# GELU feed-forward with an expert column block, then masked attention pooling

A Trainium2 kernel in raw Bass, and a series of changes to it. Each change is traced through the code, then its result is given.

A first body handles batch 0, a `Fori` loop runs batches 1 to 3 and a tail finishes the pooling of the last batch. The Tensor engine forms fc1 by seven block products per pair of hidden blocks, the first pair of batch 0 excepted, and accumulates fc2 in the four `yb` banks, while matrix operands are split into high and low parts, the high part mostly on the Scalar engine and the low part on the Vector engine. Residual sum, attention scores, masked softmax and pooling are interleaved as numbered jobs with the products: the residual sums and scores of a batch's first half with its own fc2 products, the rest with the products of the next batch. Jobs rotate through PSUM banks: `job_done` tells a reader that a bank is filled and `bank_read` that it was read. Other order between engines comes from counting semaphores such as `fc2_done`, `gelu_done`, `hslo`, `ysum` and `chain`, the last with `NCHAIN` increments per batch.

## The inputs

The reference program's inputs, by name, type and shape:

~~~text
x: float32 [4, 1024, 512]
itok_B_0_15: int32 [4]
itok_B_0_2: int32 [4]
L0_cond_fc1_w: float32 [2048, 512]
L0_cond_fc1_b: float32 [2048]
L0_cond_fc2_w: float32 [384, 2048]
L0_cond_fc2_b: float32 [384]
L0_cond_experts_w: float32 [16, 128, 2048]
L0_cond_experts_b: float32 [16, 128]
L1_cond_W1: float32 [512, 128]
L1_cond_b1: float32 [128]
L1_cond_v: float32 [128]
~~~

## The kernel

This version passes the check below. Parts that the changes do not touch are left out, as marked.

~~~python
import concourse.bass as bass
from concourse import mybir
from contextlib import ExitStack
NB, SEQ, D = 4, 1024, 512
HID, SHARED, PART = 2048, 384, 128
A = 128
P = 128
TT = 512
HC, DC, OC = HID // P, D // P, D // P
CH = SEQ // P
CT = TT // P
NEG = -1.0e30
GROUPS = 4
OUTS = 4
BC = CH // 2
TRI = slice(0, P)
CROSS = slice(P, P + CH)
SEEN = slice(P + CH, P + 2 * CH)
CNT = slice(P + 2 * CH, P + 3 * CH)
NS, NP_, NC = P + 3 * CH, P + 3 * CH + 1, P + 3 * CH + 2
MW = P + 3 * CH + 4
R_FC1, R_FC2, R_B1, R_V, R_EXP = 0, HC, HC + SHARED // P, HC + SHARED // P + 1, HC + SHARED // P + 2
NFIX, NBR = R_EXP, R_EXP + NB
PAIRS = HC // 2
KH = DC // 2
W = KH * P
A11, A12, S3, A22, S1, S2, S4 = range(7)
B11, B21, B22, T1, T2, T3, T4 = range(7)
BLOCKS = 7
P1, P5, P6, P3, P7, P2, P4 = range(7)
W_OF = {P1: A11, P5: S1, P6: S2, P3: S4, P7: S3, P2: A12, P4: A22}
X_OF = {P1: B11, P5: T1, P6: T2, P3: B22, P7: T3, P2: B21, P4: T4}
X_USER = {x: p for p, x in X_OF.items()}
IN_A = (P1, P6, P7, P4)
W_GROUPS = [(0, 1, P1), (4, 7, P3), (1, 2, P2), (2, 4, P4)]
GROUP_OF = {P1: 0, P5: 1, P6: 1, P3: 1, P7: 3, P2: 2, P4: 3}
X_SPLITS = [B11, T1, B22, T3, T2, B21, T4]
X_TILE = {B11: 0, B21: 2, B22: 3, T1: 0, T3: 1, T2: 3, T4: 2}
X_BLOCK_ROWS = [(0, 0), (0, 1), (1, 0), (1, 1)]
HEAD_SPLITS = [(x, k) for x in (B11, B21, B22, T1, T2, T3, T4) for k in range(KH)]
X_SUMS = [T1, T3, T2, T4]
NX = BLOCKS * KH
A21, B12 = S3, T1
PLAIN = [(A11, B11, 0), (A21, B11, 1), (A11, B12, 2), (A21, B12, 3), (A12, B21, 0), (A22, B21, 1), (A12, B22, 2), (A22, B22, 3)]
PLAIN_W = [A11, A21, A12, A22]
UNITS = 2 * HC
W2R = 4
HSR = 3
BANK = {"xn", "attn", "score", "stats", "bc", "sums", "sums1", "den", "pool"}
POST_P = {(0, 2): [("ysum", oc) for oc in range(OC)], (1, 0): [("x1", oc) for oc in range(OC)], (1, 1): [("attn",)],
          (1, 2): [("xn", 0), ("xn", 1)], (2, 0): [("score",), ("xn", 2)], (2, 1): [("xn", 3), ("stats",)],
          (2, 2): [("bc", 0)], (3, 0): [("bc", 1), ("expE",), ("expPW", 0)], (3, 1): [("sums",), ("sums1",)],
          (4, 0): [("expPW", 1)], (4, 1): [("den", 0, CH), ("pool", 0)], (4, 2): [("pool", 1)],
          (5, 0): [("pool", 2), ("pool", 3)], (5, 1): [("pool", 4)], (5, 2): [("pool", 5)], (6, 0): [("pool", 6)],
          (6, 1): [("pool", 7)]}
POST_U = {1: [("ysum", oc) for oc in range(OC)], 2: [("x1", 0)], 3: [("x1", 1)], 4: [("x1", 2)], 5: [("x1", 3)],
          6: [("attn",)], 7: [("xn", 0)], 8: [("xn", 1)], 9: [("xn", 2)], 10: [("xn", 3)], 11: [("score",)]}
PREP_U = {0: [("xc", 0), ("xs", 0)], 2: [("xc", 1), ("xs", 1)], 3: [("xc", 2)], 4: [("xc", 3), ("xs", 2)],
          5: [("xc", 4), ("xc", 5)], 6: [("xs", 3)], 7: [("xc", 6)], 8: [("xc", 7), ("xs", 4)], 9: [("xc", 8), ("xs", 5)],
          10: [("xc", 9)], 11: [("xc", 10), ("xs", 6)], 12: [("xc", 11), ("xc", 12)], 13: [("xs", 7)], 14: [("xc", 13)]}
EX_P = [(0, 0), (0, 1), (1, 1), (1, 2)]
EX_FIRST = [(2, 1), (3, 1), (4, 1), (5, 1)]
FIRST_P = {(6, 0): [("W1",)]}
X_LOADS = {5: ((0, 1), 3, 2), 7: ((3,), 4, 3), 8: ((2,), 6, 3)}
TAIL_ORDER = [("ysum", oc) for oc in range(OC)] + [("x1", oc) for oc in range(OC)] + [
    ("attn",), ("xn", 0), ("score",), ("xn", 1), ("xn", 2), ("stats",), ("xn", 3), ("expE",), ("bc", 0), ("bc", 1),
    ("expPW", 0), ("expPW", 1), ("sums",), ("sums1",), ("den", 0, BC)] + [("pool", c) for c in range(BC)] + [
    ("den", BC, CH)] + [("pool", c) for c in range(BC, CH)]
TAIL_ACT = [("x1", oc) for oc in range(OC)] + [
    ("attn",), ("xn", 0), ("xn", 1), ("xn", 2), ("expE",), ("xn", 3), ("expPW", 0), ("expPW", 1), ("sums",), ("sums1",)]
TAIL_DVE = [("ysum", 0), ("ysum", 1), ("x1", 0), ("ysum", 2), ("x1", 1), ("ysum", 3), ("x1", 2), ("x1", 3), ("xn", 0),
            ("score",), ("stats",), ("xn", 1), ("expE",), ("xn", 2), ("xn", 3), ("bc", 0), ("bc", 1),
            ("expPW", 0), ("expPW", 1), ("sums",), ("sums1",), ("den", 0, BC)] + [("pool", c) for c in range(BC)] + [
            ("den", BC, CH)] + [("pool", c) for c in range(BC, CH)]
def body(kind):
    rows, job = {}, 0
    def numbered(tasks):
        nonlocal job
        out = []
        for task in tasks:
            out.append((task, job))
            job += task[0] in BANK
        return out
    if kind == "tail":
        rows["p", 0, 0] = numbered(TAIL_ORDER)
        return rows, job
    for p in range(PAIRS):
        for k in range(3):
            own = (POST_P if kind == "loop" else FIRST_P).get((p, k), [])
            ex = EX_P if kind == "loop" else EX_FIRST
            rows["p", p, k] = numbered([("ex", i) for i, place in enumerate(ex) if place == (p, k)] + own)
    for u in range(HC):
        rows["u", u, 0] = numbered(POST_U.get(u, []) + PREP_U.get(u, []))
    return rows, job
FIRST, J0 = body("first")
LOOP, J = body("loop")
TAIL, _ = body("tail")
BODIES = {"first": FIRST, "loop": LOOP, "tail": TAIL}
JB, JB_TAIL = 2, 8
assert J % JB == 0 and (J0 + (NB - 1) * J) % JB == 0
def job_of(kind, b, pos):
    return pos if kind == "first" else b * J + (J0 - J + pos)
def bank_of(kind, pos):
    return pos % JB_TAIL if kind == "tail" else (pos if kind == "first" else J0 + pos) % JB
def bank_turn(kind, b, pos):
    if kind == "tail":
        return pos // JB_TAIL + ((J0 + (NB - 1) * J) // JB if pos % JB_TAIL < JB else 0)
    return pos // JB if kind == "first" else b * (J // JB) + ((J0 + pos) // JB - J // JB)
def at(kind, place, task):
    return next(pos for (where, _, _), tasks in BODIES[kind].items() for k, pos in tasks if where == place and k == task)
def w2_turn(kind, b, n):
    mine = n // W2R + 1
    return mine - HC // W2R if kind == "first" else b * (UNITS // W2R) + (mine - HC // W2R)
def hs_before(b, n):
    return (b, n - HSR) if n >= HSR else (b, {0: -2, 1: -1, 2: -3}[n])
def build(nc, x, tok_e, tok_t, fc1_w, fc2_w, exp_w, exp_b, W1, biases, out):
    f32, f32r, i32 = mybir.dt.float32, mybir.dt.float32r, mybir.dt.int32
    ALU, ACT, AX = mybir.AluOpType, mybir.ActivationFunctionType, mybir.AxisListType
    ctx = ExitStack()
    with ctx:
        begins = {}
        def sb(name, shape, dt=f32):
            begins[name] = (nc.sbuf_base + 31) // 32 * 32
            return ctx.enter_context(nc.sbuf_tensor(name, shape, dt))
        def over(host, name, tiles):
            return nc.alloc_sbuf_tensor_at(name, [P, tiles, TT], f32, offset=begins[host])
        def pb(name):
            return ctx.enter_context(nc.psum_tensor(name, [P, 512], f32))
        def sem(name):
            return ctx.enter_context(nc.semaphore(name))
        w1s = nc.dram_tensor("w1s", (PAIRS, P, BLOCKS, 2, W), f32, kind="Internal").ap()
        w2s = nc.dram_tensor("w2s", (HC, P, 2, SHARED), f32, kind="Internal").ap()
        exs = nc.dram_tensor("exs", (NB + 1, HC, P, 2, PART), f32, kind="Internal").ap()
# ... lines 134 to 153 left out
        TM = sb("TM", [P, MW])
# ... lines 155 to 161 left out
        DG = sb("DG", [CH, CH])
# ... lines 163 to 178 left out
        w2raw = [xnhf[:, i, :] for i in range(4)]
        b12h, b12l = xnl[:, 0:2, :], xnl[:, 2:4, :]
        W1raw = xnlf[:, 0, :]
        xhead = [hst[:, 8 + i, :] for i in range(4)]
        xfull, last_rows = hst[:, 0:CH, :], hst[:, CH:2 * CH, :]
        th = [gb[:, 0, :], exth[:, 1, :]]
        x1h, x1l = [xnh[:, :CT, :], xnh[:, CT:, :]], [xnl[:, :CT, :], xnl[:, CT:, :]]
        yb = [pb(f"y{i}") for i in range(OC)]
        hA, hF = pb("hA"), pb("hF")
        jb = [pb(f"j{i}") for i in range(JB)] + [hA, hF] + yb
        hp = [hA, hF, jb[0], jb[1]]
        xr_in, xhead_in = [sem(f"xr_in{i}") for i in range(4)], [sem(f"xhead_in{i}") for i in range(4)]
        xres_in = [sem(f"xres_in{i}") for i in range(OC)]
        w1raw_in, w2raw_in = [sem(f"w1raw_in{i}") for i in range(2)], [sem(f"w2raw_in{i}") for i in range(4)]
        w1_in, w1_out = [sem(f"w1_in{g}") for g in range(4)], [sem(f"w1_out{g}") for g in range(4)]
        w2_in, w2_out = [sem(f"w2_in{i}") for i in range(W2R)], [sem(f"w2_out{i}") for i in range(W2R)]
        ex_in, ex_out = sem("ex_in"), [sem(f"ex_out{i}") for i in range(2)]
        bias_in, expb_in, W1_in, type_in = sem("bias_in"), sem("expb_in"), sem("W1_in"), sem("type_in")
        out_put = [sem(f"out_put{i}") for i in range(OUTS)]
# ... lines 198 to 210 left out
        b12hi, b12lo, plain_in = sem("b12hi"), sem("b12lo"), sem("plain_in")
        ysum, x1hi, x1lo = sem("ysum"), sem("x1hi"), sem("x1lo")
        chain = sem("chain")
        exp_done = sem("exp_done")
        passed = sem("passed")
        Ehi, Elo = sem("Ehi"), sem("Elo")
        PWhi, Plo, Wlo = sem("PWhi"), sem("Plo"), sem("Wlo")
        sumhi = sem("sumhi")
        rd_done, row_sum, xfull_done = sem("rd_done"), sem("row_sum"), sem("xfull_done")
        NCHAIN, DIAG, EF = 10, 2, 4
        def wait(eng, s, value):
            if not (isinstance(value, int) and value <= 0):
                eng.wait_ge(s, value)
        def wait_used(eng, kind, b, pos):
            eng.wait_ge(bank_read[bank_of(kind, pos)], bank_turn(kind, b, pos) + 1)
        def gate(eng, s, value):
            wait(eng, s, value)
            eng.sem_inc(passed, 1)
        def run(eng, part):
            part("first", 0)
            with eng.Fori(1, NB) as b:
                part("loop", b)
            part("tail", NB)
        def half_of(place, b):
            return (0, b * 2) if place == "u" else (1, b * 2 + (-1))
        def products(b, p, i):
            return b * (PAIRS * 7) + (p * 7 + i + 1)
        def steps(b, p, per, more):
            return b * (PAIRS * per) + (p * per + more)
        def stage(b, p, more):
            return b * (PAIRS * 3) + (p * 3 + more - 3)
# ... lines 242 to 253 left out
        def _(sp):
# ... lines 255 to 313 left out
            def first_step(p, e, e1):
# ... lines 315 to 344 left out
                if p == PAIRS - 1:
                    load_x(0, 0, 3)
                    load_x(0, 0, 2)
                    for n in (12, 13):
                        sp.wait_ge(fc2_done, units(0, n, OC, OC))
                        sp.wait_ge(w2_out[n % W2R], 32 * (n // W2R + 1))
                        load_w2(0, n + 4)
# ... lines 352 to 406 left out
            def part(kind, b):
                if kind != "first":
                    sp.dma_start(ty[:, :], batch_of(tok_t, b - 1).rearrange("(o n) -> o n", o=1).to_broadcast([P, 1])
                                 ).then_inc(type_in, 16)
                if kind == "tail":
                    put_rows(kind, b, TAIL["p", 0, 0])
                    return
                e1 = expert_of((b + 1) % NB)
                for p in range(PAIRS):
                    if kind == "first":
                        first_step(p, e, e1)
                    else:
                        loop_step(b, p, e1)
                second_half(kind, b)
            def load_x_head(j, k):
                i, t = X_BLOCK_ROWS[j]
                to, done = (xr, xr_in) if k == 0 else (xhead, xhead_in)
                sp.dma_start(to[j], x_rows(0, i * KH + k, t)).then_inc(done[j], 16)
            def load_plain(m):
                sp.dma_start(w1raw[0][:, m:m + 3:2, :], fc1_w[:, 0:2, m * W:(m + 1) * W]).then_inc(w1raw_in[0] if m else plain_in, 16)
# ... lines 427 to 450 left out
        def _(pool):
            counted = [0]
            def link(ins):
                counted[0] += 1
                ins.then_inc(gstep, 1)
                pool.wait_ge(gstep, counted[0])
            def mark(ap, coef, count, cm, base=0, equal=False, fill=NEG):
                k = 1 if equal else -1
                return nc.gpsimd.affine_select(
# ... lines 460 to 473 left out
            link(nc.gpsimd.memset(ident[:, :], 0.0))
            mark(ident[:, :], -1, P, 1, equal=True, fill=1.0).then_inc(const_done, 1)
            link(nc.gpsimd.memset(ones8[:, :], 1.0))
            link(nc.gpsimd.memset(ones2[:, :].bitcast(f32), 1.0))
# ... lines 478 to 518 left out
            def part(kind, b):
                if kind == "first":
                    return
                made = [0]
                def then(ins):
                    made[0] += 1
                    ins.then_inc(gstep, 1)
                    gate(pool, gstep, b * per_mask + (before_masks - per_mask + made[0]))
                gate(pool, type_in, b * 16)
                then(nc.gpsimd.tensor_copy(tyf[:, 0:1], ty[:, :]))
                then(nc.gpsimd.tensor_scalar(tyf[:, 1:2], tyf[:, 0:1], 0.0, None, ALU.is_equal))
                then(nc.gpsimd.tensor_scalar(tyf[:, 2:3], tyf[:, 0:1], 1.0, None, ALU.is_equal))
                then(nc.gpsimd.tensor_tensor(tyf[:, 3:4], tyf[:, 1:2], tyf[:, 2:3], ALU.add))
                then(nc.gpsimd.tensor_scalar(tyf[:, 3:4], tyf[:, 3:4], -1.0, 1.0, ALU.mult, ALU.add))
                then(nc.gpsimd.tensor_scalar(kt[:, :], KS[:, :], tyf[:, 2:3], None, ALU.mult))
                then(nc.gpsimd.tensor_scalar(TM[:, :], KP[:, :], tyf[:, 1:2], None, ALU.mult))
                then(nc.gpsimd.tensor_tensor(TM[:, :], TM[:, :], kt[:, :], ALU.add))
                then(nc.gpsimd.tensor_scalar(kt[:, :], KC[:, :], tyf[:, 3:4], None, ALU.mult))
                then(nc.gpsimd.tensor_tensor(TM[:, :], TM[:, :], kt[:, :], ALU.add))
                nc.gpsimd.tensor_tensor(TM[:, :], TM[:, :], K0[:, :], ALU.add).then_inc(mask_done, 1)
                if kind == "tail":
                    pool.wait_ge(hslo, units(NB - 1, HC + CH))
                    for c in range(CH):
                        if c >= CT:
                            wait_used(pool, kind, b, at(kind, "p", ("xn", c % CT)))
                        nc.gpsimd.tensor_tensor(xfull[:, c, :], xnh[:, c, :].bitcast(f32), xnl[:, c, :].bitcast(f32),
                                                ALU.add).then_inc(xfull_done, 1)
                    return
                for p in range(PAIRS):
                    for k in range(3):
                        for task, pos in LOOP["p", p, k]:
                            if task[0] == "pool":
                                c = task[1]
                                wait_used(pool, kind, b, pos)
                                nc.gpsimd.tensor_tensor(oo[:, c % OUTS, :], oo[:, c % OUTS, :], xnl[:, c, :].bitcast(f32),
                                                        ALU.add).then_inc(row_sum, 1)
            run(pool, part)
        @block.tensor
        def _(pe):
# ... lines 558 to 561 left out
            def product(kind, b, p, i):
# ... lines 563 to 567 left out
                if i == P1:
                    wait(pe, gelu_done, steps(b, p, 4, 0))
                elif i == P5:
                    wait(pe, add_done, stage(b, p, 0))
# ... lines 572 to 595 left out
            def fc2(kind, b, n, oc):
                own = n if n >= 0 else UNITS + n
                s, slot, hslot = own % HC, own % W2R, own % HSR
                if oc == 0:
                    pe.wait_ge(hslo, units(b, n, 1, 1))
                    if kind == "first" and n < HC:
                        pe.wait_ge(w2lo, n + 1)
                    elif n >= 0:
                        pe.wait_ge(w2_in[slot], w2_turn(kind, b, n) * 32)
                    else:
                        pe.wait_ge(w2_in[slot], w2_turn("loop", b - 1, own) * 32)
                if s == 0:
                    wait(pe, ysum, (b * 2 + own // HC) * OC + (oc + 1 - OC))
                w = slice(oc * P, (oc + 1) * P)
                three(yb[oc][:, :], w2c[:, slot, 0, w], w2c[:, slot, 1, w], hs[:, hslot, 0, :], hs[:, hslot, 1, :],
                      s == 0, s == HC - 1).then_inc(fc2_done, 1)
            def job(kind, b, place, task, pos):
                if task[0] not in BANK:
# ... lines 614 to 617 left out
                if task[0] == "xn":
                    c = task[1]
                    if kind == "first" and c == 0:
                        pe.wait_ge(const_done, 1)
                    pe.wait_ge(ysum, T * OC + OC)
                    for i in range(OC):
                        last = nc.tensor.transpose(bank[:, i * P:(i + 1) * P], x1T[:, i, c * P:(c + 1) * P], ident[:, :])
                elif task[0] == "attn":
                    if kind == "first":
                        pe.wait_ge(W1lo, 1)
                    for dc in range(DC):
                        pe.wait_ge(x1lo, T * OC + (dc + 1))
                        last = three(bank[:, :], W1h[:, dc, :], W1l[:, dc, :], x1h[t][:, dc, :], x1l[t][:, dc, :],
                                     dc == 0, dc == DC - 1)
                elif task[0] == "score":
                    wait_used(pe, kind, b, at(kind, place, ("attn",)))
                    if kind == "first":
                        pe.wait_ge(vz_done, 1)
# ... lines 636 to 638 left out
                elif task[0] == "stats":
                    pe.wait_ge(chain, b * NCHAIN + (DIAG - NCHAIN))
                    nc.tensor.matmul(bank[:, CH:2 * CH], ones8[:, :], DG[:, :], start=True, stop=True)
                    nc.tensor.transpose(bank[:, 0:CH], s8[:, :], ident[0:CH, 0:CH])
                    last = nc.tensor.matmul(bank[:, 2 * CH:2 * CH + 1], rep[:, :, :].rearrange("c g k -> c (g k)"),
                                            F8[:, P:P + 1], start=True, stop=True)
                elif task[0] == "bc":
                    pe.wait_ge(chain, b * NCHAIN)
                    for i in range(CT):
                        c = task[1] * CT + i
                        last = nc.tensor.matmul(bank[:, i * P:(i + 1) * P], ident[0:CH, c:c + 1].to_broadcast([CH, P]),
                                                m8[:, :], start=True, stop=True)
                elif task[0] == "sums":
                    pe.wait_ge(Elo, b)
                    wait_used(pe, kind, b, at(kind, place, ("xn", CT - 1)))
                    for c in range(CH):
                        nc.tensor.matmul(bank[:, :], E4[:, c, :], xnh[:, c, :], start=(c == 0), stop=False)
# ... lines 656 to 659 left out
                elif task[0] == "den":
                    _, c0, c1 = task
                    pe.wait_ge(Plo, b * 2 + (c1 // BC - 2))
                    pe.wait_ge(Wlo, b * 2 + (c1 // BC - 2))
                    wait_used(pe, kind, b, at(kind, place, ("sums1",)))
                    for c in range(c0, c1):
                        two = bank[:, 2 * c:2 * c + 2]
# ... lines 667 to 674 left out
            def step(kind, b, p):
                def group(i):
                    fc2(kind, b, 2 * p - 2 + i // OC, i % OC)
                def jobs(k):
                    for task, pos in BODIES[kind]["p", p, k]:
                        job(kind, b, "p", task, pos)
                if kind == "first" and p == 0:
                    plain_pair()
                    return
                product(kind, b, p, P1)
                product(kind, b, p, P5)
                group(0)
                product(kind, b, p, P6)
                group(1)
                jobs(0)
                product(kind, b, p, P3)
                group(2)
                product(kind, b, p, P7)
                group(3)
                jobs(1)
                product(kind, b, p, P2)
                group(4)
                product(kind, b, p, P4)
                for i in (5, 6, 7):
                    group(i)
                jobs(2)
            def part(kind, b):
                if kind == "tail":
                    for oc in range(OC):
                        for n in (-2, -1):
                            fc2(kind, b, n, oc)
                    for task, pos in TAIL["p", 0, 0]:
                        job(kind, b, "p", task, pos)
                    return
                for p in range(PAIRS):
                    step(kind, b, p)
                for u in range(HC):
                    for oc in range(OC):
                        fc2(kind, b, HC - 2 + u, oc)
                    for task, pos in BODIES[kind]["u", u, 0]:
                        job(kind, b, "u", task, pos)
            run(pe, part)
        @block.scalar
        def _(act):
# ... lines 719 to 736 left out
            def split_w2(n):
                slot = n % W2R
                act.wait_ge(w2raw_in[n % 4], 32 * (n // 4 + 1))
                if n >= W2R:
                    act.wait_ge(fc2_done, units(0, n - W2R, OC, OC))
                    act.wait_ge(w2_out[slot], 32 * (n // W2R))
                hi(w2c[:, slot, 0, :], w2raw[n % 4]).then_inc(w2hi, 1)
            def snap(kind, b, p, i):
                bank, to, order = {P1: (hA, gb[:, 0, :], 1), P5: (hF, hst[:, 2 * p + 1, :], 2), P6: (hA, hst[:, 2 * p, :], 3)}[i]
                if i == P1:
                    if p > 0:
                        act.wait_ge(hslo, units(b, 2 * p - 2, 1, 1))
                    elif kind == "loop":
                        act.wait_ge(job_done, job_of("loop", b - 1, at("loop", "u", ("score",))) + 1)
                elif kind == "loop":
                    act.wait_ge(hslo, units(b, 2 * p - HC + (i == P5), 1, 1))
# ... lines 753 to 755 left out
                hi(to, bank[:, :]).then_inc(snap_done, 1)
            def gelu(b, p, order):
                m = 2 * p + (order in (2, 4))
                tile = {1: hst[:, 2 * p, :], 2: hst[:, 2 * p + 1, :], 3: gb[:, 0, :], 4: gb[:, 1, :]}[order]
                if order < 4:
                    act.wait_ge(add_done, stage(b, p, order))
                else:
                    act.wait_ge(fc1_done, products(b, p, P4))
                    wait(act, hslo, units(b, 2 * p, 1, 0))
                nc.scalar.activation(tile, hA[:, :] if order == 4 else tile, ACT.Gelu, bias=bcol[:, R_FC1 + m:R_FC1 + m + 1]
                                     ).then_inc(gelu_done, 1)
            def gelu_plain(m):
                tile, done = [(gb[:, 0, :], 4), (gb[:, 1, :], 5), (hst[:, 0, :], 6), (hst[:, 1, :], 7)][m]
                act.wait_ge(fc1_done, done)
                nc.scalar.activation(tile, hp[m][:, :], ACT.Gelu, bias=bcol[:, R_FC1 + m % 2:R_FC1 + m % 2 + 1]
                                     ).then_inc(gelu_done, 1)
            def split_h(b, n, order=None):
                s = n % HC
                if n < HC:
                    tile = gb[:, s % 2, :]
                    act.wait_ge(gelu_done, steps(b, s // 2, 4, order or 3 + s % 2))
                else:
                    tile = hst[:, s, :]
                    act.wait_ge(gelu_done, steps(b, s // 2, 4, 1 + s % 2))
                before, m = hs_before(b, n)
                wait(act, fc2_done, units(before, m, OC, OC))
                hi(hs[:, n % HSR, 0, :], tile).then_inc(hshi, 1)
            def task_part(kind, b, place, task, pos):
                t, T = half_of(place, b)
                bank = jb[bank_of(kind, pos)]
                if task[0] in ("xn", "attn", "sums", "sums1"):
                    act.wait_ge(job_done, job_of(kind, b, pos) + 1)
                if task[0] == "xc":
                    k, x_ = task[1] // BLOCKS, X_SPLITS[task[1] % BLOCKS]
                    if x_ in (B11, B21, B22):
                        act.wait_ge(xr_in[X_TILE[x_]], b * 32 + (32 + 16 * k))
                    else:
                        act.wait_ge(xsum, sums_of_x(b, 4 * k + X_SUMS.index(x_)))
                    act.wait_ge(fc1_done, products(b, PAIRS - 1, X_USER[x_]))
                    hi(xch[:, x_, k, :], xr[X_TILE[x_]]).then_inc(xhi, 1)
                elif task[0] == "ex":
                    k = task[1]
                    act.wait_ge(ex_in, b * 64 + 16 * (k + 1))
                    if k == 0:
                        act.wait_ge(xlo, splits_of_x(b, NX - 1))
                    wait(act, ex_out[k % 2], b * 64 + 32 * (k // 2))
                    hi(Ph[:, 4 * (k % 2):4 * (k % 2) + 4, :].rearrange("p c n -> p (c n)"), exr).then_inc(exhi, 1)
                elif task[0] == "W1":
                    act.wait_ge(W1_in, 16)
                    hi(W1h[:, :, :].rearrange("p c a -> p (c a)"), W1raw).then_inc(W1hi, 1)
                elif task[0] == "x1":
                    oc = task[1]
                    act.wait_ge(ysum, T * OC + (oc + 1))
                    if oc == 0 and kind == "first":
                        act.wait_ge(w2lo, HC)
                    if oc == 0 and kind == "loop" and place == "u":
                        wait_used(act, kind, b, at(kind, "p", ("pool", CH - 1)))
                    hi(x1h[t][:, oc, :], x1T[:, oc, :]).then_inc(x1hi, 1)
                elif task[0] == "xn":
                    hi(xnh[:, t * CT + task[1], :], bank[:, :]).then_inc(xnhi, 1)
                elif task[0] == "attn":
                    if t == 0:
                        act.wait_ge(hslo, units(b, HC - 2, 1, 1))
                    nc.scalar.activation(th[t], bank[:, :], ACT.Tanh, bias=bcol[:, R_B1:R_B1 + 1]
                                         ).then_inc(bank_read[bank_of(kind, pos)], 1)
                elif task[0] == "expE":
                    act.wait_ge(chain, b * NCHAIN + (EF - NCHAIN))
                    nc.scalar.activation(Ef[:, :], Ef[:, :], ACT.Exp).then_inc(exp_done, 1)
                elif task[0] == "expPW":
                    h = task[1]
                    wait_used(act, kind, b, at(kind, place, ("bc", h)))
                    half, cs = slice(h * TT, (h + 1) * TT), slice(h * BC, (h + 1) * BC)
                    for tile in (Pf, Wf):
                        nc.scalar.activation(tile[:, half], tile[:, half], ACT.Exp).then_inc(exp_done, 1)
                    act.wait_ge(ex_out[h], b * 64 if kind == "tail" else b * 64 + 64)
                    act.wait_ge(exlo, b * 4 if kind == "tail" else b * 4 + 4)
                    for i, (part_, full) in enumerate(((Ph, Pf), (Ws, Wf))):
                        act.wait_ge(exp_done, b * 5 + (2 * h + i - 3))
                        hi(part_[:, cs, :].rearrange("p c n -> p (c n)"), full[:, half]).then_inc(PWhi, 1)
                elif task[0] == "sums":
                    hi(Bs[:, :], bank[:, :]).then_inc(sumhi, 1)
                elif task[0] == "sums1":
                    hi(B1s[:, :], bank[:, 0:2]).then_inc(sumhi, 1)
            def step(kind, b, p):
                def tasks(k):
                    for task, pos in BODIES[kind]["p", p, k]:
                        task_part(kind, b, "p", task, pos)
                if kind == "first" and p == 0:
                    return
                early = kind == "first" and p == 1
                snap(kind, b, p, P1)
                snap(kind, b, p, P5)
                if early:
                    split_head(T3, 0)
                    split_head(T3, 1)
                    split_w1(1, 2)
                    split_w1(1, 3)
                elif kind == "first":
                    split_w1(p + 1, 0)
                    split_w2(2 * p)
                snap(kind, b, p, P6)
                if early:
                    split_head(T4, 0)
                    split_head(T4, 1)
                    split_h(b, 1)
                    split_w2(1)
                    split_w1(p + 1, 0)
                    split_w2(2 * p)
                tasks(0)
                if kind == "first":
                    split_w1(p + 1, 1)
                gelu(b, p, 1)
                gelu(b, p, 2)
                if kind == "first":
                    split_w2(2 * p + 1)
                tasks(1)
                gelu(b, p, 3)
                split_h(b, 2 * p)
                gelu(b, p, 4)
                split_h(b, 2 * p + 1)
                if kind == "first":
                    split_w1(p + 1, 2)
                    split_w1(p + 1, 3)
                tasks(2)
            def part(kind, b):
                if kind == "tail":
                    for task in TAIL_ACT:
                        task_part(kind, b, "p", task, at("tail", "p", task))
                    return
                for p in range(PAIRS):
                    step(kind, b, p)
                for u in range(HC):
                    split_h(b, HC + u)
                    for task, pos in BODIES[kind]["u", u, 0]:
                        task_part(kind, b, "u", task, pos)
            def split_head(x_, k):
                src, landed = (xr, xr_in) if k == 0 else (xhead, xhead_in)
                if x_ in (B11, B21, B22):
                    act.wait_ge(landed[X_TILE[x_]], 16)
                else:
                    act.wait_ge(hsum, X_SUMS.index(x_) * KH + k + 1)
                hi(xch[:, x_, k, :], src[X_TILE[x_]]).then_inc(xhi, 1)
# ... lines 898 to 914 left out
            split_head(T1, 1)
            split_w1(1, 0)
            split_w1(1, 1)
            act.wait_ge(bias_in, 16)
            gelu_plain(0)
            split_w2(0)
            split_head(T2, 0)
            split_head(T2, 1)
            gelu_plain(1)
            split_h(0, 0, 1)
            gelu_plain(2)
            gelu_plain(3)
            run(act, part)
        @block.vector
        def _(dve):
            def lo(out_, in_, hi_):
                return nc.vector.tensor_tensor(out_, in_, hi_.bitcast(f32), ALU.subtract)
            def task_part(kind, b, place, task, pos):
                t, T = half_of(place, b)
                bk = bank_of(kind, pos)
                bank, used = jb[bk], bank_read[bk]
                if task[0] in ("score", "stats", "bc", "den", "pool"):
                    dve.wait_ge(job_done, job_of(kind, b, pos) + 1)
# ... lines 938 to 949 left out
                elif task[0] == "W1":
# ... lines 951 to 955 left out
                    diagonal = vz[:, :, :].rearrange("p c n -> p (c n)")
                    nc.vector.tensor_copy(diagonal[:, ::CH + 1], bcol[:, R_V:R_V + 1].to_broadcast([P, CH])
                                          ).then_inc(vz_done, 1)
                elif task[0] == "ysum":
                    oc = task[1]
                    bias = (bcol[:, R_FC2 + oc:R_FC2 + oc + 1] if oc < OC - 1 else
                            bcol[:, bass.ds(b + (R_EXP + (0 if place == "u" else -1)), 1)])
                    if kind == "first":
                        dve.wait_ge(expb_in, 16 * NB)
                    dve.wait_ge(xres_in[oc], T * 16 + 16)
                    done = (HC - 2) * OC + 2 * oc + 2 if kind == "tail" else (HC - 1) * OC + oc + 1
                    dve.wait_ge(fc2_done, T * (HC * OC) + done)
                    nc.vector.scalar_tensor_tensor(x1T[:, oc, :], yb[oc][:, :], bias, x1T[:, oc, :],
                                                   ALU.add, ALU.add).then_inc(ysum, 1)
                elif task[0] == "x1":
                    oc = task[1]
                    dve.wait_ge(x1hi, T * OC + (oc + 1))
                    if oc == 0 and kind == "loop" and place == "u":
                        dve.wait_ge(row_sum, b * CH)
                    lo(x1l[t][:, oc, :], x1T[:, oc, :], x1h[t][:, oc, :]).then_inc(x1lo, 1)
                elif task[0] == "xn":
                    c = t * CT + task[1]
                    dve.wait_ge(xnhi, T * CT + (task[1] + 1))
                    lo(xnl[:, c, :], bank[:, :], xnh[:, c, :]).then_inc(used, 1)
                elif task[0] == "score":
                    if t == 0:
                        nc.vector.tensor_copy(s8a[:, :], bank[0:CH, 0:P]).then_inc(used, 1)
                    else:
                        nc.vector.tensor_tensor(s8[:, :], bank[0:CH, 0:P], s8a[:, :], ALU.add).then_inc(used, 1)
                        wait_used(dve, kind, b, pos)
                        maxima(b)
                elif task[0] == "stats":
                    nc.vector.tensor_copy(st[:, :], bank[:, 0:2 * CH + 1]).then_inc(used, 1)
                    dve.wait_ge(mask_done, b)
                    wait_used(dve, kind, b, pos)
# ... lines 991 to 1029 left out
                elif task[0] == "den":
                    cs = slice(task[1], task[2])
                    nc.vector.tensor_tensor(rd[:, cs], bank[:, 2 * task[1]:2 * task[2]].rearrange("p (c k) -> p c k", k=2)[:, :, 0],
                                            TM[:, CNT][:, cs], ALU.mult).then_inc(used, 1)
                    wait_used(dve, kind, b, pos)
                    nc.vector.reciprocal(rd[:, cs], rd[:, cs]).then_inc(rd_done, 1)
                elif task[0] == "pool":
                    c = task[1]
                    if c >= OUTS and kind != "tail":
                        dve.wait_ge(out_put[c % OUTS], b * (16 * CH // OUTS) + 16 * (c // OUTS - CH // OUTS))
                    if c == 0 or kind == "tail" and c == BC:
                        dve.wait_ge(rd_done, b + c // BC)
                    if kind == "tail":
                        dve.wait_ge(xfull_done, c + 1)
                        nc.vector.scalar_tensor_tensor(last_rows[:, c, :], bank[:, :], rd[:, c:c + 1], xfull[:, c, :],
                                                       ALU.mult, ALU.add).then_inc(used, 1)
                        return
                    nc.vector.scalar_tensor_tensor(oo[:, c % OUTS, :], bank[:, :], rd[:, c:c + 1], xnh[:, c, :].bitcast(f32),
                                                   ALU.mult, ALU.add).then_inc(used, 1)
            def sum_of_x(b, k, x_):
                to, a, c = {T1: (0, 1, 0), T3: (1, 3, 1), T2: (3, 3, 0), T4: (2, 2, 3)}[x_]
                split_before = {T1: B11, T2: B22, T4: B21}.get(x_)
                if x_ in (T1, T3):
                    dve.wait_ge(xr_in[a], b * 32 + (32 + 16 * k))
                if split_before is not None:
                    dve.wait_ge(xlo, splits_of_x(b + 1, k * BLOCKS + X_SPLITS.index(split_before)))
                wait(dve, xsum, sums_of_x(b, 4 * k + X_SUMS.index(x_) - 1))
                nc.vector.tensor_tensor(xr[to], xr[a], xr[c], ALU.subtract).then_inc(xsum, 1)
            def link(ins, b, number):
                ins.then_inc(chain, 1)
                dve.wait_ge(chain, b * NCHAIN + (number - NCHAIN))
            def maxima(b):
                link(nc.vector.tensor_tensor_scan(F8[:, 1:P + 1], s8[:, :], s8[:, :], NEG, ALU.max, ALU.max), b, 1)
                nc.vector.tensor_scalar(DG[:, :], ident[0:CH, 0:CH], F8[:, P:P + 1], None, ALU.mult).then_inc(chain, 1)
                nc.vector.tensor_tensor_scan(G8[:, P - 1::-1], s8[:, P - 1::-1], s8[:, P - 1::-1], NEG, ALU.max, ALU.max
                                             ).then_inc(chain, 1)
            def row_maxima(b):
                nc.vector.tensor_tensor(Ef[:, :], st[:, 0:CH], st[:, CH:2 * CH], ALU.subtract).then_inc(chain, 1)
                link(nc.vector.tensor_tensor(t88[:, :], st[0:CH, CH:2 * CH], TM[0:CH, SEEN], ALU.add), b, 5)
                nc.vector.reduce_max(mc[:, :], t88[:, :], AX.X).then_inc(chain, 1)
                link(nc.vector.tensor_scalar(m0[:, :], s8[:, :], TM[0:CH, NC:NC + 1], None, ALU.add), b, 7)
                link(nc.vector.scalar_tensor_tensor(m0[:, :], G8[:, 1:P + 1], TM[0:CH, NP_:NP_ + 1], m0[:, :],
                                                    ALU.add, ALU.max), b, 8)
                link(nc.vector.scalar_tensor_tensor(m0[:, :], F8[:, 0:P], TM[0:CH, NS:NS + 1], m0[:, :],
                                                    ALU.add, ALU.max), b, 9)
                nc.vector.tensor_scalar(m8[:, :], m0[:, :], mc[:, :], -1.0, ALU.max, ALU.mult).then_inc(chain, 1)
            def split_w1(p, g):
                lo_, hi_, _ = W_GROUPS[g]
# ... lines 1078 to 1080 left out
            def split_w2(n):
                slot = n % W2R
                dve.wait_ge(w2hi, n + 1)
                lo(w2c[:, slot, 1, :], w2raw[n % 4], w2c[:, slot, 0, :]).then_inc(w2lo, 1)
            def add(b, p, order):
                tile, bank, i = {1: (hst[:, 2 * p, :], hF, P3), 2: (hst[:, 2 * p + 1, :], hA, P7), 3: (gb[:, 0, :], hF, P2)}[order]
                dve.wait_ge(fc1_done, products(b, p, i))
                dve.wait_ge(snap_done, stage(b, p, 3))
                nc.vector.tensor_tensor(tile, bank[:, :], tile, ALU.add).then_inc(add_done, 1)
            def split_h(b, n):
                s = n % HC
                tile = gb[:, s % 2, :] if n < HC else hst[:, s, :]
                dve.wait_ge(hshi, units(b, n, 1, 1))
                lo(hs[:, n % HSR, 1, :], tile, hs[:, n % HSR, 0, :]).then_inc(hslo, 1)
            def step(kind, b, p):
                def tasks(k):
                    for task, pos in BODIES[kind]["p", p, k]:
                        task_part(kind, b, "p", task, pos)
                if kind == "first" and p == 0:
                    return
                if kind == "first" and p == 1:
                    add(b, p, 1)
                    split_head(T4, 0)
                    split_head(T4, 1)
                    add(b, p, 2)
                    split_h(b, 1)
                    split_w2(1)
                    split_w1(p + 1, 0)
                    split_w2(2 * p)
                    split_w1(p + 1, 1)
                else:
                    if kind == "first":
                        split_w1(p + 1, 0)
                        split_w2(2 * p)
                    tasks(0)
                    add(b, p, 1)
                    if kind == "first":
                        split_w1(p + 1, 1)
                    add(b, p, 2)
                if kind == "first":
                    split_w2(2 * p + 1)
                tasks(1)
                add(b, p, 3)
                split_h(b, 2 * p)
                split_h(b, 2 * p + 1)
                if kind == "first":
                    split_w1(p + 1, 2)
                    split_w1(p + 1, 3)
                tasks(2)
            def part(kind, b):
                if kind == "tail":
                    for task in TAIL_DVE:
                        task_part(kind, b, "p", task, at("tail", "p", task))
                    return
                for p in range(PAIRS):
                    step(kind, b, p)
                for u in range(HC):
                    split_h(b, HC + u)
                    for task, pos in BODIES[kind]["u", u, 0]:
                        task_part(kind, b, "u", task, pos)
            def split_plain(w):
                dve.wait_ge(w1hi, PLAIN_W.index(w) + 1)
                lo(w1c[:, w, 1, :], w1raw[0][:, w, :], w1c[:, w, 0, :]).then_inc(w1lo, 1)
            def split_head(x_, k):
                src = xr if k == 0 else xhead
                dve.wait_ge(xhi, HEAD_SPLITS.index((x_, k)) + 1)
                lo(xcl[:, x_, k, :], src[X_TILE[x_]], xch[:, x_, k, :]).then_inc(xlo, 1)
# ... lines 1148 to 1150 left out
            def sum_head(x_, k):
# ... lines 1152 to 1160 left out
                wait(dve, hsum, X_SUMS.index(x_) * KH + k)
                nc.vector.tensor_tensor(src[to], src[a], src[c], ALU.subtract).then_inc(hsum, 1)
            split_plain(A11)
            split_head(B11, 0)
# ... lines 1165 to 1195 left out
def kernel(**inputs):
# ... lines 1197 to 1212 left out
    for name, a in laid_out.items():
        a = np.ascontiguousarray(a)
        arrays[f"in_{name}"] = a
        args.append(nc.dram_tensor(f"in_{name}", a.shape, mybir.dt.from_np(a.dtype), kind="ExternalInput").ap())
    args.append(nc.dram_tensor("out_x", (NB, SEQ, D), mybir.dt.float32, kind="ExternalOutput").ap())
# ... lines 1218 to 1221 left out
~~~

## The check

Each version is built for the chip and then run in the instruction-level simulator with its race detector on. The run must end, and the outputs must be finite and agree with the reference within bounds. A version can fail by a data race (a PSUM bank conflict among them), a semaphore race, a deadlock, NaN or inf, wrong values, a read of memory that it has not written, or a refusal by the build. The simulator fills memory that was never written with NaN and refuses most reads of bytes that still belong to an earlier tile.

## Change 1, to the kernel above

~~~diff
--- before.py
+++ after.py
@@ -1059,10 +1059,10 @@
                 ins.then_inc(chain, 1)
                 dve.wait_ge(chain, b * NCHAIN + (number - NCHAIN))
             def maxima(b):
-                link(nc.vector.tensor_tensor_scan(F8[:, 1:P + 1], s8[:, :], s8[:, :], NEG, ALU.max, ALU.max), b, 1)
-                nc.vector.tensor_scalar(DG[:, :], ident[0:CH, 0:CH], F8[:, P:P + 1], None, ALU.mult).then_inc(chain, 1)
                 nc.vector.tensor_tensor_scan(G8[:, P - 1::-1], s8[:, P - 1::-1], s8[:, P - 1::-1], NEG, ALU.max, ALU.max
                                              ).then_inc(chain, 1)
+                link(nc.vector.tensor_tensor_scan(F8[:, 1:P + 1], s8[:, :], s8[:, :], NEG, ALU.max, ALU.max), b, 2)
+                nc.vector.tensor_scalar(DG[:, :], ident[0:CH, 0:CH], F8[:, P:P + 1], None, ALU.mult).then_inc(chain, 1)
             def row_maxima(b):
                 nc.vector.tensor_tensor(Ef[:, :], st[:, 0:CH], st[:, CH:2 * CH], ALU.subtract).then_inc(chain, 1)
                 link(nc.vector.tensor_tensor(t88[:, :], st[0:CH, CH:2 * CH], TM[0:CH, SEEN], ALU.add), b, 5)
@@ -1129,8 +1129,8 @@
                 tasks(2)
             def part(kind, b):
                 if kind == "tail":
-                    for task in TAIL_DVE:
-                        task_part(kind, b, "p", task, at("tail", "p", task))
+                    for task, pos in TAIL["p", 0, 0]:
+                        task_part(kind, b, "p", task, pos)
                     return
                 for p in range(PAIRS):
                     step(kind, b, p)
~~~

The change runs the `G8` scan first in `maxima`, links the `F8` scan at count 2 and writes `DG` third, and makes the Vector engine's tail follow `TAIL_ORDER`. Two things are to be checked: whether the `chain` count awaited by `stats` on the Tensor engine implies that `DG` is written, and whether the Vector engine's tail order can complete alongside `TAIL_ACT` and the Tensor engine's order.

`maxima` now adds to `chain` with the `G8` scan, then with the `F8` scan through `link(..., b, 2)`, then with the `tensor_scalar` into `DG`. `link` holds the Vector engine at the second count before `DG` is issued. Each batch adds `NCHAIN` = 10, so the tail, with b = 4, starts at 30: `F8` makes 32 and `DG` makes 33. On the Tensor engine `stats` waits for `b * NCHAIN + (DIAG - NCHAIN)`, and `DIAG` is still 2, so for 32. The count that releases the write of `DG` also releases the matmul that reads `DG[:, :]`. `stats` is position 5, the first tail job in bank 5 of eight, so no earlier tail job's read in that bank orders the two.

For the tail order, the Vector engine now takes `xn` 1 and 2 before `stats`. The Tensor engine writes both before `stats`, and `TAIL_ACT` handles both before `expE`, which waits for 34. The Vector engine then reaches `stats` before `xn` 3, so no circle closes. The read of `DG` stays unordered with its write.

Verdict: it fails with a data race.

Result: the version failed with a data race.

~~~text
RaceCondition: Single-core race (core 0)
READ(DG) without proper synchronization with prior op WRITE(DG) which is DVE instruction #636, but this READ is only synchronized with DVE instructions through #635.
Prior Instruction I-6574 : DVE TensorScalarPtr wait:S[chain]>=32 out=[dt.float32@DG_set:[[8, 8], [1, 8]]] in=[dt.float32@ident_set:[[128, 8], [1, 8]], dt.float32@F8_set+128:[[129, 8], [1, 1]]] op0=AluOpType.mult reverse0=False op1=AluOpType.bypass reverse1=False apply_transpose=False is_tensor_scalar_addr=False is_scalar_tensor_tensor=False is_tensor_tensor_scan=False negate_second_output=False  update:S[chain]++1
[cut]
~~~

## Change 2, to the kernel above

~~~diff
--- before.py
+++ after.py
@@ -62,16 +62,10 @@
 EX_FIRST = [(2, 1), (3, 1), (4, 1), (5, 1)]
 FIRST_P = {(6, 0): [("W1",)]}
 X_LOADS = {5: ((0, 1), 3, 2), 7: ((3,), 4, 3), 8: ((2,), 6, 3)}
-TAIL_ORDER = [("ysum", oc) for oc in range(OC)] + [("x1", oc) for oc in range(OC)] + [
-    ("attn",), ("xn", 0), ("score",), ("xn", 1), ("xn", 2), ("stats",), ("xn", 3), ("expE",), ("bc", 0), ("bc", 1),
-    ("expPW", 0), ("expPW", 1), ("sums",), ("sums1",), ("den", 0, BC)] + [("pool", c) for c in range(BC)] + [
-    ("den", BC, CH)] + [("pool", c) for c in range(BC, CH)]
-TAIL_ACT = [("x1", oc) for oc in range(OC)] + [
-    ("attn",), ("xn", 0), ("xn", 1), ("xn", 2), ("expE",), ("xn", 3), ("expPW", 0), ("expPW", 1), ("sums",), ("sums1",)]
-TAIL_DVE = [("ysum", 0), ("ysum", 1), ("x1", 0), ("ysum", 2), ("x1", 1), ("ysum", 3), ("x1", 2), ("x1", 3), ("xn", 0),
-            ("score",), ("stats",), ("xn", 1), ("expE",), ("xn", 2), ("xn", 3), ("bc", 0), ("bc", 1),
-            ("expPW", 0), ("expPW", 1), ("sums",), ("sums1",), ("den", 0, BC)] + [("pool", c) for c in range(BC)] + [
-            ("den", BC, CH)] + [("pool", c) for c in range(BC, CH)]
+TAIL_ORDER = [("ysum", 0), ("x1", 0), ("ysum", 1), ("x1", 1), ("ysum", 2), ("x1", 2), ("ysum", 3), ("x1", 3),
+              ("attn",), ("xn", 0), ("score",), ("xn", 1), ("stats",),
+              ("expE",), ("xn", 2), ("xn", 3), ("bc", 0), ("bc", 1), ("sums",), ("sums1",), ("expPW", 0), ("expPW", 1),
+              ("den", 0, BC)] + [("pool", c) for c in range(BC)] + [("den", BC, CH)] + [("pool", c) for c in range(BC, CH)]
 def body(kind):
     rows, job = {}, 0
     def numbered(tasks):
@@ -96,7 +90,7 @@
 LOOP, J = body("loop")
 TAIL, _ = body("tail")
 BODIES = {"first": FIRST, "loop": LOOP, "tail": TAIL}
-JB, JB_TAIL = 2, 8
+JB, JB_TAIL = 2, 4
 assert J % JB == 0 and (J0 + (NB - 1) * J) % JB == 0
 def job_of(kind, b, pos):
     return pos if kind == "first" else b * J + (J0 - J + pos)
@@ -217,7 +211,7 @@
         PWhi, Plo, Wlo = sem("PWhi"), sem("Plo"), sem("Wlo")
         sumhi = sem("sumhi")
         rd_done, row_sum, xfull_done = sem("rd_done"), sem("row_sum"), sem("xfull_done")
-        NCHAIN, DIAG, EF = 10, 2, 4
+        NCHAIN, DIAG = 10, 3
         def wait(eng, s, value):
             if not (isinstance(value, int) and value <= 0):
                 eng.wait_ge(s, value)
@@ -700,8 +694,8 @@
                 jobs(2)
             def part(kind, b):
                 if kind == "tail":
-                    for oc in range(OC):
-                        for n in (-2, -1):
+                    for n in (-2, -1):
+                        for oc in range(OC):
                             fc2(kind, b, n, oc)
                     for task, pos in TAIL["p", 0, 0]:
                         job(kind, b, "p", task, pos)
@@ -819,7 +813,7 @@
                     nc.scalar.activation(th[t], bank[:, :], ACT.Tanh, bias=bcol[:, R_B1:R_B1 + 1]
                                          ).then_inc(bank_read[bank_of(kind, pos)], 1)
                 elif task[0] == "expE":
-                    act.wait_ge(chain, b * NCHAIN + (EF - NCHAIN))
+                    act.wait_ge(chain, b * NCHAIN + (DIAG + 1 - NCHAIN))
                     nc.scalar.activation(Ef[:, :], Ef[:, :], ACT.Exp).then_inc(exp_done, 1)
                 elif task[0] == "expPW":
                     h = task[1]
@@ -879,8 +873,8 @@
                 tasks(2)
             def part(kind, b):
                 if kind == "tail":
-                    for task in TAIL_ACT:
-                        task_part(kind, b, "p", task, at("tail", "p", task))
+                    for task, pos in TAIL["p", 0, 0]:
+                        task_part(kind, b, "p", task, pos)
                     return
                 for p in range(PAIRS):
                     step(kind, b, p)
@@ -963,8 +957,7 @@
                     if kind == "first":
                         dve.wait_ge(expb_in, 16 * NB)
                     dve.wait_ge(xres_in[oc], T * 16 + 16)
-                    done = (HC - 2) * OC + 2 * oc + 2 if kind == "tail" else (HC - 1) * OC + oc + 1
-                    dve.wait_ge(fc2_done, T * (HC * OC) + done)
+                    dve.wait_ge(fc2_done, T * (HC * OC) + ((HC - 1) * OC + oc + 1))
                     nc.vector.scalar_tensor_tensor(x1T[:, oc, :], yb[oc][:, :], bias, x1T[:, oc, :],
                                                    ALU.add, ALU.add).then_inc(ysum, 1)
                 elif task[0] == "x1":
@@ -1059,10 +1052,10 @@
                 ins.then_inc(chain, 1)
                 dve.wait_ge(chain, b * NCHAIN + (number - NCHAIN))
             def maxima(b):
-                link(nc.vector.tensor_tensor_scan(F8[:, 1:P + 1], s8[:, :], s8[:, :], NEG, ALU.max, ALU.max), b, 1)
-                nc.vector.tensor_scalar(DG[:, :], ident[0:CH, 0:CH], F8[:, P:P + 1], None, ALU.mult).then_inc(chain, 1)
                 nc.vector.tensor_tensor_scan(G8[:, P - 1::-1], s8[:, P - 1::-1], s8[:, P - 1::-1], NEG, ALU.max, ALU.max
                                              ).then_inc(chain, 1)
+                link(nc.vector.tensor_tensor_scan(F8[:, 1:P + 1], s8[:, :], s8[:, :], NEG, ALU.max, ALU.max), b, 2)
+                nc.vector.tensor_scalar(DG[:, :], ident[0:CH, 0:CH], F8[:, P:P + 1], None, ALU.mult).then_inc(chain, 1)
             def row_maxima(b):
                 nc.vector.tensor_tensor(Ef[:, :], st[:, 0:CH], st[:, CH:2 * CH], ALU.subtract).then_inc(chain, 1)
                 link(nc.vector.tensor_tensor(t88[:, :], st[0:CH, CH:2 * CH], TM[0:CH, SEEN], ALU.add), b, 5)
@@ -1129,8 +1122,8 @@
                 tasks(2)
             def part(kind, b):
                 if kind == "tail":
-                    for task in TAIL_DVE:
-                        task_part(kind, b, "p", task, at("tail", "p", task))
+                    for task, pos in TAIL["p", 0, 0]:
+                        task_part(kind, b, "p", task, pos)
                     return
                 for p in range(PAIRS):
                     step(kind, b, p)
~~~

The change gives all engines one reordered `TAIL_ORDER` over four banks, makes the tail's `fc2` loop unit-major with a matching `ysum` wait, and reorders `maxima` with new `chain` counts. Two things are to be checked: whether the `chain` counts awaited by `stats` and `expE` cover the writes of `DG` and `Ef`, and whether four-bank reuse under the shared order leaves no circular wait.

`maxima` adds to `chain` three times: `G8`, `F8` with `link(..., b, 2)`, then `DG`. In the tail b is 4 and the count starts at 30. `stats` waits for `b * NCHAIN + (DIAG - NCHAIN)`, which is 33 with `DIAG` 3, a total that includes the `DG` write. `row_maxima` opens with the subtraction into `Ef`, the fourth increment, and `expE` waits with `DIAG + 1`, so for 34. Both buffers are covered.

A job takes bank `pos % JB_TAIL`, so its predecessor there stands four positions back: `stats` (4) follows `attn` (0), `xn` 2 follows `xn` 0, `xn` 3 follows `score`, `bc` 0 follows `xn` 1, up to `pool` 7 (20) after the second `den` (16). Tensor, Scalar and Vector engines all walk `TAIL["p", 0, 0]`. `score` waits for `attn`, `sums` for `xn` 3, `expPW` for `bc` and `den` for `sums1`, and each of these stands earlier in the list. `ysum` needs only `fc2_done` and its loaded row. No wait points forward, so no circle exists.

Verdict: it passes the check.

Result: the version passed the check.

## Change 3, to the kernel above

~~~diff
--- before.py
+++ after.py
@@ -963,8 +963,7 @@
                     if kind == "first":
                         dve.wait_ge(expb_in, 16 * NB)
                     dve.wait_ge(xres_in[oc], T * 16 + 16)
-                    done = (HC - 2) * OC + 2 * oc + 2 if kind == "tail" else (HC - 1) * OC + oc + 1
-                    dve.wait_ge(fc2_done, T * (HC * OC) + done)
+                    dve.wait_ge(fc2_done, T * (HC * OC) + ((HC - 1) * OC + oc + 1))
                     nc.vector.scalar_tensor_tensor(x1T[:, oc, :], yb[oc][:, :], bias, x1T[:, oc, :],
                                                    ALU.add, ALU.add).then_inc(ysum, 1)
                 elif task[0] == "x1":
~~~

The change makes the tail's `ysum` wait for `fc2_done` use the formula of the other bodies, leaving the Tensor engine's tail `fc2` order as it was. Two things are to be checked: whether the count awaited for each `oc` implies that both remaining `fc2` groups of `yb[oc]` have finished, and whether the Tensor engine reaches each awaited count without itself needing a later `ysum`.

Before the tail the Tensor engine has finished 126 units of four `fc2` groups, a count of 504. Its tail loop takes `oc` outermost and both units inside, so the second group of `yb[oc]` completes at 506 + 2·oc: 506, 508, 510, 512. In the tail T is 7, and `ysum` now waits for 7·64 + 60 + `oc` + 1, which is 509, 510, 511, 512. Each awaited count is at or above the needed one, with equality at `oc` 3. The Trainium skill's page "PSUM — Partial Sum Buffer" states that matmuls start and complete in program order, so a count of that size includes both groups of its bank.

The tail calls `fc2` with n = -2 and -1, so `own` is 30 and 31 and `s` is 14 and 15. The `ysum` wait in `fc2` is under `if s == 0:` and is not taken. What remains are waits on `hslo` and `w2_in` at `oc == 0`. All eight groups are issued before the first `job` of the tail, so the count climbs to 512 without any `ysum`.

Verdict: it passes the check.

Result: the version passed the check.

## Change 4, on top of change 2

~~~diff
--- before.py
+++ after.py
@@ -179,7 +179,7 @@
         x1h, x1l = [xnh[:, :CT, :], xnh[:, CT:, :]], [xnl[:, :CT, :], xnl[:, CT:, :]]
         yb = [pb(f"y{i}") for i in range(OC)]
         hA, hF = pb("hA"), pb("hF")
-        jb = [pb(f"j{i}") for i in range(JB)] + [hA, hF] + yb
+        jb = [pb(f"j{i}") for i in range(JB)] + [hA, hF]
         hp = [hA, hF, jb[0], jb[1]]
         xr_in, xhead_in = [sem(f"xr_in{i}") for i in range(4)], [sem(f"xhead_in{i}") for i in range(4)]
         xres_in = [sem(f"xres_in{i}") for i in range(OC)]
@@ -211,7 +211,7 @@
         PWhi, Plo, Wlo = sem("PWhi"), sem("Plo"), sem("Wlo")
         sumhi = sem("sumhi")
         rd_done, row_sum, xfull_done = sem("rd_done"), sem("row_sum"), sem("xfull_done")
-        NCHAIN, DIAG = 10, 3
+        NCHAIN, DIAG, EF = 10, 2, 4
         def wait(eng, s, value):
             if not (isinstance(value, int) and value <= 0):
                 eng.wait_ge(s, value)
~~~

The change drops the `yb` banks from `jb`, sets `DIAG` to 2 and defines `EF` as 4, leaving `maxima` and the `chain` waits' expressions as they are. Two things are to be checked: whether the `chain` count awaited by `stats` implies that `DG` is written, and whether the count awaited by `expE` on the Scalar engine implies that the subtraction into `Ef` has finished.

In the version it starts from, `maxima` adds to `chain` with `G8` first, `F8` second and `DG` third, and `link(..., b, 2)` keeps `DG` from being issued before the second count. In the tail b is 4 and the count starts at 30, so `F8` completes 32 and `DG` completes 33. With `DIAG` 2, `stats` waits for 4·10 + (2 - 10) = 32. At that count the Vector engine may start writing `DG` and the Tensor engine may start its matmul on `DG[:, :]`. `stats` is position 4, in bank 0, whose predecessor `attn` is read by the Scalar engine, so reuse of the bank adds no order against the `DG` write.

`expE` still waits with `DIAG + 1 - NCHAIN`, now 33, and `EF` enters no wait. The subtraction into `Ef` is the fourth increment, 34, so the activation on `Ef` is a second fault. It is met later: its wait opens only at 33, whereas the read of `DG` is released one increment earlier, at 32. That read has no order against its write.

Verdict: it fails with a data race.

Result: the version failed with a data race.

~~~text
RaceCondition: Single-core race (core 0)
READ(DG) without proper synchronization with prior op WRITE(DG) which is DVE instruction #636, but this READ is only synchronized with DVE instructions through #635.
Prior Instruction I-6578 : DVE TensorScalarPtr wait:S[chain]>=32 out=[dt.float32@DG_set:[[8, 8], [1, 8]]] in=[dt.float32@ident_set:[[128, 8], [1, 8]], dt.float32@F8_set+128:[[129, 8], [1, 1]]] op0=AluOpType.mult reverse0=False op1=AluOpType.bypass reverse1=False apply_transpose=False is_tensor_scalar_addr=False is_scalar_tensor_tensor=False is_tensor_tensor_scan=False negate_second_output=False  update:S[chain]++1
[cut]
~~~

## Change 5, on top of change 2

~~~diff
--- before.py
+++ after.py
@@ -179,7 +179,7 @@
         x1h, x1l = [xnh[:, :CT, :], xnh[:, CT:, :]], [xnl[:, :CT, :], xnl[:, CT:, :]]
         yb = [pb(f"y{i}") for i in range(OC)]
         hA, hF = pb("hA"), pb("hF")
-        jb = [pb(f"j{i}") for i in range(JB)] + [hA, hF] + yb
+        jb = [pb(f"j{i}") for i in range(JB)] + [hA, hF]
         hp = [hA, hF, jb[0], jb[1]]
         xr_in, xhead_in = [sem(f"xr_in{i}") for i in range(4)], [sem(f"xhead_in{i}") for i in range(4)]
         xres_in = [sem(f"xres_in{i}") for i in range(OC)]
@@ -763,11 +763,11 @@
                 act.wait_ge(fc1_done, done)
                 nc.scalar.activation(tile, hp[m][:, :], ACT.Gelu, bias=bcol[:, R_FC1 + m % 2:R_FC1 + m % 2 + 1]
                                      ).then_inc(gelu_done, 1)
-            def split_h(b, n, order=None):
+            def split_h(b, n):
                 s = n % HC
                 if n < HC:
                     tile = gb[:, s % 2, :]
-                    act.wait_ge(gelu_done, steps(b, s // 2, 4, order or 3 + s % 2))
+                    act.wait_ge(gelu_done, steps(b, s // 2, 4, 3 + s % 2))
                 else:
                     tile = hst[:, s, :]
                     act.wait_ge(gelu_done, steps(b, s // 2, 4, 1 + s % 2))
@@ -915,7 +915,7 @@
             split_head(T2, 0)
             split_head(T2, 1)
             gelu_plain(1)
-            split_h(0, 0, 1)
+            split_h(0, 0)
             gelu_plain(2)
             gelu_plain(3)
             run(act, part)
~~~

The change drops the `yb` banks from `jb` and removes the `order` argument from the Scalar engine's `split_h`, so every call derives its `gelu_done` count from `n`. Two things are to be checked: whether every index that `bank_of` returns lies within the shortened `jb`, and whether the `gelu_done` count awaited by `split_h(0, 0)` is reached by work issued ahead of that call.

The shortened `jb` holds the `JB` = 2 job banks, `hA` and `hF`, four entries. In the tail `bank_of` returns `pos % JB_TAIL` with `JB_TAIL` 4, so 0 to 3, and in the other bodies a value modulo 2. `hp` uses `jb[0]` and `jb[1]`. Every index is inside the list.

`split_h(0, 0)` has s = 0 and n < `HC`, so it waits for `steps(0, 0, 4, 3)`, which is 3. Ahead of it on the Scalar engine stand `gelu_plain(0)` and `gelu_plain(1)`, each adding 1 to `gelu_done`: 2. The third increment belongs to `gelu_plain(2)`, the next call after `split_h(0, 0)` on the same engine. The Trainium skill's page "PSUM — Partial Sum Buffer" gives ScalarE a strict FIFO queue, so the later activation cannot pass the wait.

The wait for 3 needs `gelu_plain(2)`, and `gelu_plain(2)` needs that wait to end. `hshi` stays 0, the Vector engine's `split_h` waits for 1, `hslo` stays 0, and `product` with `P1` on the Tensor engine waits for `gelu_done` at 4. Nothing moves again.

Verdict: it deadlocks.

Result: the version deadlocked.

~~~text
DeadlockException: Deadlock detected!
simulate(): machine quiescent with 13 timeline(s) still parked — deadlock:
  Core 0: ACT waits for an instruction of its own.
  The program has branches, so an instruction said to be still to come may never run.
  Core 0: ACT is stuck at I-4234 (Activation, kernel.py:714): gelu_done (Sem158) is 2 and must be >= 3. ACT I-4236 (Activation, kernel.py:764) would add 1, but comes 1 instruction after this wait, on the same engine; 61 more instructions would add to it.
  Core 0: DVE is stuck at I-5561 (TensorTensor, kernel.py:925): hshi (Sem159) is 0 and must be >= 1. ACT I-4234 (Activation, kernel.py:714) would add 1, but ACT is stuck at it; 63 more instructions would add to it.
  Core 
~~~

## Change 6, on top of change 2

~~~diff
--- before.py
+++ after.py
@@ -179,7 +179,7 @@
         x1h, x1l = [xnh[:, :CT, :], xnh[:, CT:, :]], [xnl[:, :CT, :], xnl[:, CT:, :]]
         yb = [pb(f"y{i}") for i in range(OC)]
         hA, hF = pb("hA"), pb("hF")
-        jb = [pb(f"j{i}") for i in range(JB)] + [hA, hF] + yb
+        jb = [pb(f"j{i}") for i in range(JB)] + [hA, hF]
         hp = [hA, hF, jb[0], jb[1]]
         xr_in, xhead_in = [sem(f"xr_in{i}") for i in range(4)], [sem(f"xhead_in{i}") for i in range(4)]
         xres_in = [sem(f"xres_in{i}") for i in range(OC)]
@@ -694,8 +694,8 @@
                 jobs(2)
             def part(kind, b):
                 if kind == "tail":
-                    for n in (-2, -1):
-                        for oc in range(OC):
+                    for oc in range(OC):
+                        for n in (-2, -1):
                             fc2(kind, b, n, oc)
                     for task, pos in TAIL["p", 0, 0]:
                         job(kind, b, "p", task, pos)
~~~

The change drops the `yb` banks from `jb` and makes the tail's `fc2` calls run both units for one `oc` before the next `oc`. Two things are to be checked: whether the `fc2_done` count awaited by each tail `ysum` implies that `yb[oc]` holds both units, and whether every index that `bank_of` returns lies within the shortened `jb`.

The tail starts with 126 units of four groups done, a `fc2_done` count of 504. With `oc` outermost, unit -2 of `yb[oc]` completes at 505 + 2·oc and unit -1 at 506 + 2·oc, so both are present at 506, 508, 510 and 512. `ysum` waits for `T * (HC * OC) + ((HC - 1) * OC + oc + 1)` with T = 7: 509, 510, 511 and 512. No awaited count is below the needed one, and the Trainium skill's page "PSUM — Partial Sum Buffer" states that matmuls complete in program order. `s` is 14 and 15 in these calls, so `fc2` waits for no `ysum`, and all eight groups precede the first tail job.

The list `jb` now has `JB` + 2 = 4 entries: two job banks, `hA` and `hF`. The tail's 21 jobs have positions 0 to 20, and `pos % JB_TAIL` with `JB_TAIL` 4 gives 0 to 3. The first and loop bodies take positions modulo 2. `hp` indexes the list only at `jb[0]` and `jb[1]`. Each lookup finds a bank.

Verdict: it passes the check.

Result: the version passed the check.
